# A change to a kernel

A Trainium2 kernel in raw Bass. Each change is traced through the code before it is run; then its result is given, and at the end why.

## The inputs

From the reference program:

~~~python
kernel_name = 'mk_seq_preln_d1_jaxref_r4_02b838'
_drawn_inputs = setup_inputs
def setup_inputs(seed: int=0):
    np.random.seed(seed)
    _w = jnp.asarray
    def _L0_attn_setup():
        import jax, jax.numpy as jnp
        import numpy as np
        NUM_HEADS = 16
        key = jax.random.key(seed)
        ks = jax.random.split(key, 4)
        B, S, D = (2, 512, 256)
        x = jax.random.normal(ks[0], (B, S, D), dtype=jnp.float32)
        W_exp = jax.random.normal(ks[1], (D, 3 * D), dtype=jnp.float32) * (1.0 / np.sqrt(D))
        b_exp = jnp.zeros((3 * D,), dtype=jnp.float32)
        W_comp = jax.random.normal(ks[2], (D, D), dtype=jnp.float32) * (1.0 / np.sqrt(D))
        b_comp = jnp.zeros((D,), dtype=jnp.float32)
        return {'x': x, 'W_exp': W_exp, 'b_exp': b_exp, 'W_comp': W_comp, 'b_comp': b_comp}
    _L0_attn_in = _L0_attn_setup()
    def _L0_ffn_setup():
        import jax, jax.numpy as jnp
        import numpy as np
        DIM = 256
        HIDDEN = 768
        SCALE = 1.0 / 127.0
        def _dequant(w_int, dtype):
            return w_int.astype(dtype) * jnp.asarray(SCALE, dtype)
        key = jax.random.key(seed)
        k_x, k_g, k_u, k_d = jax.random.split(key, 4)
        x = jax.random.normal(k_x, (4, 512, DIM), dtype=jnp.float32)
        w_gate = jax.random.randint(k_g, (HIDDEN, DIM), -127, 128, dtype=jnp.int32)
        w_up = jax.random.randint(k_u, (HIDDEN, DIM), -127, 128, dtype=jnp.int32)
        w_down = jax.random.randint(k_d, (DIM, HIDDEN), -127, 128, dtype=jnp.int32)
        return {'x': x, 'w_gate': w_gate, 'w_up': w_up, 'w_down': w_down}
    _L0_ffn_in = _L0_ffn_setup()
    _d = {'L0_attn_x': _L0_attn_in['x'], 'L0_attn_W_exp': _L0_attn_in['W_exp'], 'L0_attn_b_exp': _L0_attn_in['b_exp'], 'L0_attn_W_comp': _L0_attn_in['W_comp'], 'L0_attn_b_comp': _L0_attn_in['b_comp'], 'L0_ffn_w_gate': _L0_ffn_in['w_gate'], 'L0_ffn_w_up': _L0_ffn_in['w_up'], 'L0_ffn_w_down': _L0_ffn_in['w_down']}
    _x0 = _d['L0_attn_x']
    _d['L0_attn_x'] = jax.random.normal(jax.random.fold_in(jax.random.key(seed), 1), (2, 2048, 256), dtype=_x0.dtype)
    del _x0
    return _d
def setup_inputs(seed=0):
    import zlib
    import numpy as np
    out = dict(_drawn_inputs(seed))
    spreads = {'L0_attn_b_exp': (0.0, 0.1), 'L0_attn_b_comp': (0.0, 0.1)}
    factors = {}
    for name, (base, spread) in spreads.items():
        noise = np.random.default_rng([zlib.crc32(name.encode()), seed]).standard_normal(out[name].shape)
        drawn = base * np.exp(spread * noise) if base else spread * noise
        out[name] = jnp.asarray(drawn.astype(out[name].dtype))
    for name, factor in factors.items():
        out[name] = (out[name] * factor).astype(out[name].dtype)
    return out
~~~

## The kernel

This version passes the check below. Parts that the changes do not touch are left out, as marked.

~~~python
import concourse.bass as bass
from concourse import mybir
from contextlib import ExitStack
F32 = mybir.dt.float32
F32R = mybir.dt.float32r
I32 = mybir.dt.int32
ALU = mybir.AluOpType
ACT = mybir.ActivationFunctionType
AX = mybir.AxisListType
P = 128
B, S, D = 2, 2048, 256
H = 16
HD = D // H
TOK = B * S
FH = 768
EPS = 1e-5
SCALE = HD ** -0.5
W_SCALE = 1.0 / 127.0
CH = 512
NCH = TOK // CH
CT = CH // P
KD = D // P
QKT = 2 * D // P
VB = D * CT // CH
MF = FH // P
QC = S // CH
KT = S // P
# ... lines 28 to 41 stand in the diff
W_FIRST = 12
HB = 3
FREE = 1
def sbuf(nc, ctx, name, shape, dt=F32):
    return ctx.enter_context(nc.sbuf_tensor(name, shape, dt))
def wait_apart(eng, sem, count, passed):
    eng.wait_ge(sem, count)
    if not isinstance(count, int):
        eng.sem_inc(passed, 1)
def banks(nc, ctx, name, n):
    return [ctx.enter_context(nc.psum_tensor(f"{name}{i}", [P, CH], F32)) for i in range(n)]
class Operands:
    def __init__(self, nc, ctx, b):
        self.b = b
        self.q = sbuf(nc, ctx, f"q_sb{b}", [P, UH, S], F32R)
        self.k = sbuf(nc, ctx, f"k_sb{b}", [P, PAIRS, S], F32R)
        self.v = sbuf(nc, ctx, f"v_sb{b}", [P, KT, UH, VW])
        self.loaded = [ctx.enter_context(nc.semaphore(f"loaded{b}_{c}")) for c in range(QC)]
        self.v_loaded = [ctx.enter_context(nc.semaphore(f"v_loaded{b}_{c}")) for c in range(QC)]
    def load(self, sp, qk_scratch, v_scratch, g, c):
        b, here = self.b, slice(c * CH, (c + 1) * CH)
        toks = slice(b * S + c * CH, b * S + (c + 1) * CH)
# ... lines 64 to 78 stand in the diff
        w = sbuf(nc, ctx, "w", [P, KD, 3 * D])
        w_hi = sbuf(nc, ctx, "w_hi", [P, KD, 3 * D], F32R)
        w_lo = sbuf(nc, ctx, "w_lo", [P, KD, 3 * D], F32R)
        bqk = sbuf(nc, ctx, "bqk", [P, QKT])
        bv = sbuf(nc, ctx, "bv", [P, D])
        xt = sbuf(nc, ctx, "xt", [P, CT, D])
        xn = sbuf(nc, ctx, "xn", [P, CT, D])
        stats = sbuf(nc, ctx, "stats", [P, CT, 6])
        meanvar = sbuf(nc, ctx, "meanvar", [P, CT, 2])
        var_eps = sbuf(nc, ctx, "var_eps", [P, CT])
# ... lines 89 to 97 stand in the diff
        w_in, b_in, x_in = sem("w_in"), sem("b_in"), sem("x_in")
        ident_set, ident_made, exponent_set = sem("ident_set"), sem("ident_made"), sem("exponent_set")
        w_hi_done, w_lo_done = sem("w_hi_done"), sem("w_lo_done")
        stats_done, aggr_done, rstd_done, normed = sem("stats_done"), sem("aggr_done"), sem("rstd_done"), sem("normed")
# ... lines 102 to 109 stand in the diff
        def _(sp):
            def load_x(n):
                sp.dma_start(xt[:], x[bass.ds(n * CH, CH), :].rearrange("(t p) d -> p t d", p=P)).then_inc(x_in, 16)
            def store(n):
                for m in range(QKT):
                    sp.wait_ge(qk_lo_done, n * QKT + (m + 1 + QKT))
                    for part, half in enumerate((qk_hi, qk_lo)):
# ... lines 117 to 124 stand in the diff
            load_x(0)
            sp.dma_start(w[:], w_exp.rearrange("(k p) n -> p k n", p=P)).then_inc(w_in, 16)
            sp.dma_start(bqk[:], b_exp[0:2 * D].rearrange("(m p) -> p m", p=P),
                         allow_slow_non_contiguous=True).then_inc(b_in, 16)
            sp.dma_start(bv[:], b_exp[2 * D:3 * D].rearrange("(a d) -> a d", a=1).to_broadcast([P, D])).then_inc(b_in, 16)
            for n in range(2):
                sp.wait_ge(normed, (n + 1) * CT)
                load_x(n + 1)
            with sp.Fori(0, QC) as n:
                sp.wait_ge(normed, (n + 3) * CT)
                load_x(n + 3)
                store(n)
            for m in range(QKT):
                sp.wait_ge(qk_stored[m], QC * 32 + FREE)
# ... lines 139 to 158 stand in the diff
            pool.wait_ge(ident_set, 1)
            pool.affine_select(out=ident[:], in_=ident[:], compare_op=ALU.not_equal, fill=1.0, base=0,
                               pattern=[[-1, P]], channel_multiplier=1).then_inc(ident_made, 1)
            def inverse_deviation(n):
                wait_apart(pool, aggr_done, n * CT + CT, passed)
                pool.tensor_scalar(var_eps[:], meanvar[:, :, 1], EPS, None, ALU.add).then_inc(eps_added, 1)
                pool.wait_ge(eps_added, n + 1)
# ... lines 166 to 182 stand in the diff
        def _(act):
            def xT_high(n, b):
                for k in range(KD):
                    act.wait_ge(turned, n * KD + k + 1)
                    act.activation(xT_hi[:, b, k, :], t_ps[k][:], ACT.Copy).then_inc(xT_hi_done, 1)
            def qk_high(n):
                for m in range(QKT):
                    act.wait_ge(qk_full, n * QKT + m + 1)
                    act.wait_ge(qk_stored[m], n * 32 + FREE)
                    act.activation(qk_hi[:, m, :], qk_ps[m][:], ACT.Identity, bias=bqk[:, m:m + 1]
# ... lines 193 to 197 left out
            with act.Fori(0, NCH // 2 - 1) as i:
# ... lines 199 to 201 left out
            xT_high(NCH - 1, 1)
            qk_high(NCH - 2)
            qk_high(NCH - 1)
        @block.vector
        def _(dve):
            def norm(n):
                dve.wait_ge(x_in, n * 16 + 16)
                for t in range(CT):
                    dve.bn_stats(stats[:, t, :], xt[:, t, :]).then_inc(stats_done, 1)
                for t in range(CT):
                    wait_apart(dve, stats_done, n * CT + t + 1, passed)
                    dve.bn_aggr(meanvar[:, t, :], stats[:, t, :]).then_inc(aggr_done, 1)
                dve.wait_ge(rstd_done, n + 1)
# ... lines 215 to 221 left out
            def qkv_low(n):
                for m in range(QKT):
                    dve.wait_ge(qk_hi_done, n * QKT + m + 1)
                    dve.scalar_tensor_tensor(out=qk_lo[:, m, :], in0=qk_ps[m][:], scalar=bqk[:, m:m + 1],
                                             in1=qk_hi[:, m, :].bitcast(F32), op0=ALU.add, op1=ALU.subtract).then_inc(qk_lo_done, 1)
# ... lines 227 to 237 stand in the diff
            xT_low(0, 0)
            norm(1)
            with dve.Fori(0, NCH // 2 - 1) as i:
                for b in range(2):
# ... lines 242 to 244 left out
            xT_low(NCH - 1, 1)
            qkv_low(NCH - 2)
            qkv_low(NCH - 1)
        @block.tensor
        def _(pe):
            def turn(n):
# ... lines 251 to 253 left out
                for k in range(KD):
                    for t in range(CT):
                        mm = pe.transpose(t_ps[k][:, t * P:(t + 1) * P], xn[:, t, k * P:(k + 1) * P], ident[:])
                    mm.then_inc(turned, 1)
            terms = [(w_hi, xT_hi), (w_lo, xT_hi), (w_hi, xT_lo)]
            def project_chunk(n, b):
                pe.wait_ge(xT_lo_done, n * KD + KD)
                for m in range(QKT):
                    pe.wait_ge(qk_lo_done, n * QKT + (m + 1))
# ... lines 263 to 266 left out
                for t in range(CT):
                    if t % 2 == 0:
                        pe.wait_ge(v_done, n * 2 + (t // 2 + 1))
                    for i, (k, (wx, xx)) in enumerate([(k, t_) for k in range(KD) for t_ in terms]):
                        mm = pe.matmul(v_ps[t // 2][:, (t % 2) * D:(t % 2 + 1) * D], xx[:, b, k, t * P:(t + 1) * P],
                                       wx[:, k, 2 * D:3 * D], start=(i == 0), stop=(i == 3 * KD - 1))
                    if t % 2:
                        mm.then_inc(v_full, 1)
# ... lines 275 to 277 left out
            with pe.Fori(0, NCH // 2 - 1) as i:
# ... lines 279 to 281 left out
            turn(NCH - 1)
            project_chunk(NCH - 2, 0)
            project_chunk(NCH - 1, 1)
def maxima_events():
    steps = []
    for c in range(QC):
        events = []
        for t in range(CT):
            events += [("scores", c, t, (h,), x) for h in range(UH) for x in range(c)]
            n = {0: UH, 1: 2 if c else 1}.get(t, 1)
            events += [("scores", c, t, tuple(range(h, h + n)), c) for h in range(0, UH, n)]
        at = [len(events) * i // (CT * (c + 1)) for i in range(CT * (c + 1) + 1)]
        steps += [events[lo:hi] for lo, hi in zip(at, at[1:])]
    return steps
def ring_events(first, last):
    maxima = maxima_events()
    steps = []
    for i in range(JU):
        u, a = divmod(i + LEAD, JU)
        now = [] if last and u else [(u, e) for e in maxima[a]]
        for c in range(QC):
            end, start = STEPS_BEFORE[c + 1] + 1, STEPS_BEFORE[c] + 2
            if a == end % JU and not (last and u - end // JU > 0):
                now.append((u - end // JU, ("max_rows", c)))
            if i == start and not (first and c == 0):
                now.append((0 if c else -1, ("ctx_rows", (c - 1) % QC)))
        steps.append(now)
    return steps
def first_events():
# ... lines 311 to 322 stand in the diff
        ident_r = sbuf(nc, ctx, "ident_r", [P, P], F32R)
        part_max = sbuf(nc, ctx, "part_max", [P, 2, CT * UH, QC])
        row_max = sbuf(nc, ctx, "row_max", [P, 2, CT * UH])
        neg_max = sbuf(nc, ctx, "neg_max", [P, 2, CT * UH, 2])
# ... lines 327 to 333 stand in the diff
        room = probs[:].rearrange("p n e q -> p (n e q)")
        WN = MF * D
        w_int = [room[:, 0:WN].bitcast(I32), room[:, WN:2 * WN].bitcast(I32)]
# ... lines 337 to 343 stand in the diff
        ring_full, ring_free, passed = sem("ring_full"), sem("ring_free"), sem("passed1")
        max_done, max_hi_done, max_split = sem("max_done"), sem("max_hi_done"), sem("max_split")
# ... lines 346 to 352 stand in the diff
        last_events = sum(map(len, ring_events(False, True)))
        assert step_len % RING == 0 and sum(map(len, ring_events(True, False))) == step_len - 1
        NDIAG = CT * PAIRS
        before = STEPS_BEFORE
        ORDER = [(c, jj) for c in range(QC) for jj in range(CT * (c + 1))]
        LAG = 2
        SC, PC = PAIRS, PRING // PAIRS
# ... lines 360 to 363 left out
        def slot_base(first):
            return before_steps if first else before_steps - 1
        def in_step(unit, event, s, first=False, last=False):
            return ring_start(s) + ([e for now in ring_events(first, last) for e in now].index((unit, event)) + 1)
        def all_steps(eng, step):
            step(0, 0, True, False)
            with eng.Fori(0, UG - 1) as i:
                step(i, 1, False, False)
                step(i + 1, 0, False, False)
            step(UG - 1, 1, False, True)
        block = ctx.enter_context(nc.Block())
        @block.sync
        def _(sp):
            def place_max(b, c, through):
                sp.wait_ge(ring_free, through)
                for h in range(UH):
                    sp.dma_start(ops[b].q[ROWS:ROWSM, h, c * CH:(c + 1) * CH].bitcast(F32),
                                 max_rows[2 * h:2 * h + 2, c % 2, :].bitcast(F32)).then_inc(max_loaded[c % 2], 16)
            def store_ctx(i, b, c, through):
                wait_apart(sp, ring_free, through, passed)
                toks = slice(b * S + c * CH, b * S + (c + 1) * CH)
                to = ctx_scratch[toks, bass.ds(i * (UH * HD), UH * HD)].rearrange("(t p) f -> p t f", p=P)
                sp.dma_start(to, ctx_out[:, c % 2].rearrange("p (t h) d -> p t (h d)", h=UH)).then_inc(ctx_stored[c % 2], 16)
            def step(i, b, first, last):
                s = i * 2 + b
# ... lines 389 to 398 stand in the diff
                    if kind == "max_rows":
                        place_max(b ^ unit, c, in_step(unit, event, s, first, last))
                    if kind == "ctx_rows":
                        store_ctx(i + (b - 1 if unit else 0), b ^ -unit, c, in_step(unit, event, s, first, last))
                    if kind != "scores" and chunk < QC and not last:
                        ops[1 - b].load(sp, qk_scratch, v_scratch, i + b, chunk)
# ... lines 405 to 420 stand in the diff
            pool.wait_ge(mask_zero, 1)
            pool.affine_select(out=mask[:], in_=mask[:], compare_op=ALU.is_ge, fill=NEG,
                               base=0, pattern=[[-1, P]], channel_multiplier=1).then_inc(mask_made, 1)
            pool.wait_ge(mask_made, 1)
            for w in range(3):
                pool.wait_ge(w_in[w], 16)
                if w:
                    pool.wait_ge(w_rest, w)
                pool.tensor_copy(w_f32, w_int[w % 2]).then_inc(w_cast, 1)
                pool.wait_ge(w_rounded, w + 1)
                if w:
# ... lines 432 to 445 stand in the diff
                    for r in range(CT):
                        j = before[c] + CT * c + r
                        for pair in range(PAIRS):
                            n = PAIRS * j + pair
                            wait_apart(pool, probs_done, s * (PAIRS * JU) + (n + 1 + SC), passed)
                            at = probs[:, n % PRING, :, P * r:P * (r + 1)]
                            pool.affine_select(out=at, in_=at, compare_op=ALU.is_ge, fill=0.0, base=0,
# ... lines 453 to 455 left out
        def _(act):
            act.sem_inc(probs_done, SC)
            act.sem_inc(out_copied, FREE)
            for w in range(3):
# ... lines 460 to 463 left out
                for part, to in enumerate([(gu_hi, gu_lo), (gu_hi, gu_lo), (wd_hi, wd_lo)][w]):
                    to = to[:, w].rearrange("p k f -> p (k f)") if w < 2 else to[:].rearrange("p m d -> p (m d)")
                    for r in range(W_BANKS):
                        q = (2 * w + part) * W_BANKS + r
                        act.wait_ge(w_turned, q + 1)
                        act.activation(to[:, r * CH:(r + 1) * CH], score_banks[q % 4], ACT.Copy).then_inc(w_kept, 1)
            def copy_out(u, c):
                act.wait_ge(pv_done, u * JU + (before[c + 1] + PC))
                if not (isinstance(u, int) and u * QC + c < 2):
                    act.wait_ge(inv_done, u * QC + (c - 1))
                act.activation(ctxT[:, c % 2, :], out_ps[:], ACT.Copy).then_inc(out_copied, 1)
            def step(i, b, first, last):
                s = i * 2 + b
                for c, jj in ORDER:
                    j = before[c] + jj
                    lo = P * max(0, jj - CT * c)
                    for pair in range(PAIRS):
                        n = PAIRS * j + pair
                        act.wait_ge(scores_full, s * (PAIRS * JU) + (n + 1))
                        if pair == 0:
                            act.wait_ge(pv_done, s * JU + (j + 1))
                        act.activation(probs[:, n % PRING, :, lo:CH], score_ps[pair][:, :, lo:CH], ACT.Exp,
                                       scale=SCALE).then_inc(probs_done, 1)
                    if jj == LAG - 1 and not (first and c == 0):
                        copy_out(*((s, c - 1) if c else (s - 1, QC - 1)))
            act.wait_ge(w_turned, 6 * W_BANKS)
            all_steps(act, step)
            copy_out(2 * UG - 1, QC - 1)
        @block.vector
        def _(dve):
            def take(u, event, k, start):
                kind, c = event[0], event[1]
                bank = ring[k % RING]
                dve.wait_ge(ring_full, start + 1)
                if kind == "scores":
                    _, _, t, heads, x = event
                    n = P * (t + 1) if x == c else CH
                    at = t * UH + heads[0]
                    dve.tensor_reduce(part_max[:, c % 2, at:at + len(heads), x],
# ... lines 503 to 516 left out
                elif kind == "max_rows":
                    if not (isinstance(u, int) and u * QC + c < 2):
                        dve.wait_ge(max_loaded[c % 2], u * 128 + 64 * (c // 2))
                    dve.tensor_copy(max_rows[:, c % 2, :], bank[0:2 * UH, :]).then_inc(ring_free, 1)
                else:
                    rows = bank[:].rearrange("p (n w) -> p n w", w=VW)
                    dve.reciprocal(inv_sum[:, c % 2], rows[:, :, HD]).then_inc(inv_done, 1)
                    if not (isinstance(u, int) and u * QC + c < 2):
                        dve.wait_ge(ctx_stored[c % 2], u * 32 + 16 * (c // 2))
                    dve.wait_ge(inv_done, u * QC + (c + 1))
                    dve.tensor_tensor(ctx_out[:, c % 2], rows[:, :, 0:HD],
                                      inv_sum[:, c % 2, :, None].to_broadcast([P, CT * UH, HD]), ALU.mult).then_inc(ring_free, 1)
            dve.tensor_copy(ident_r[:], ident[:]).then_inc(mask_rounded, 1)
# ... lines 530 to 540 left out
        def _(pe):
            pe.sem_inc(pv_done, PC)
            def fill(u, b, event, k, start):
                kind, c = event[0], event[1]
# ... lines 545 to 558 left out
                elif kind == "max_rows":
                    pe.wait_ge(max_split, u * QC + (c + 1))
# ... lines 561 to 563 left out
                else:
                    pe.wait_ge(out_copied, u * QC + (c + 1 + FREE))
# ... lines 566 to 568 left out
            def scores(s, b, c, jj, pair):
                n = PAIRS * (before[c] + jj) + pair
                lo = P * max(0, jj - CT * c)
                pe.wait_ge(probs_done, s * (PAIRS * JU) + (n - PAIRS + 1 + SC))
# ... lines 573 to 576 left out
            def weigh(u, b, c, jj):
# ... lines 578 to 580 left out
                if diag == 0:
                    pe.wait_ge(ops[b].v_loaded[c], loads_of(u, b, V_LOADS))
                if jj == 0:
                    pe.wait_ge(out_copied, u * QC + (c + FREE))
                if diag >= 0:
                    pe.wait_ge(probs_masked, u * (QC * NDIAG) + (NDIAG * c + PAIRS * (diag + 1)))
                else:
                    pe.wait_ge(probs_done, u * (PAIRS * JU) + (PAIRS * (j + 1) + SC))
                for h in range(UH):
                    mm = pe.matmul(out_ps[VW * h:VW * (h + 1), lo:CH], ops[b].v[:, jj, h, :],
                                   probs[:, (PAIRS * j + h // 2) % PRING, h % 2, lo:CH],
                                   start=(jj == 0), stop=(jj == CT * (c + 1) - 1), skip_group_check=True)
                mm.then_inc(pv_done, 1)
            def loads_of(u, b, dmas):
                return u * (dmas // 2) + (dmas // 2) * (2 - b)
            def turn_weights(q):
# ... lines 597 to 601 left out
                for a in range(CT):
                    block_ = r * CT + a
                    at = (block_ % MF) * D + (block_ // MF) * P if w < 2 else (block_ % KD) * FH + (block_ // KD) * P
                    mm = pe.transpose(score_banks[q % 4][:, a * P:(a + 1) * P], (w_lo if part else w_hi)[:, at:at + P], ident[:])
# ... lines 606 to 608 left out
            for (c, jj), now in zip(ORDER, prologue):
                if jj == 0:
                    pe.wait_ge(ops[0].loaded[c], QK_LOADS)
# ... lines 612 to 618 left out
            def step(i, b, first, last):
                s = i * 2 + b
                pending = [] if first else [(s - 1, 1 - b, *ORDER[a - LAG]) for a in range(LAG)]
                k = 0
                def fills(events):
                    nonlocal k
                    for unit, event in events:
                        fill(s + unit, b ^ (unit == 1), event, slot_base(first) + k, ring_start(s) + k)
                        k += 1
                for j, ((c, jj), now) in enumerate(zip(ORDER, ring_events(first, last))):
                    ahead, a = divmod(j + LEAD, JU)
                    if ORDER[a][1] == 0 and not (last and ahead):
                        buffer = b ^ ahead
                        pe.wait_ge(ops[buffer].loaded[ORDER[a][0]], loads_of(s + ahead, buffer, QK_LOADS))
# ... lines 633 to 639 left out
                    if len(pending) > LAG:
                        weigh(*pending.pop(0))
                    fills(now[3:])
            all_steps(pe, step)
# ... lines 644 to 661 stand in the diff
        x1_kept = sbuf(nc, ctx, "x1_kept", [P, CT, D])
        stats = sbuf(nc, ctx, "stats2", [P, CT, 6])
        meanvar = sbuf(nc, ctx, "meanvar2", [P, CT, 2])
        var_eps = sbuf(nc, ctx, "var_eps2", [P, CT])
# ... lines 666 to 671 left out
        h_hi = sbuf(nc, ctx, "h_hi", [P, MF, CH], F32R)
        h_lo = sbuf(nc, ctx, "h_lo", [P, MF, CH], F32R)
        res = sbuf(nc, ctx, "res", [P, CT, D])
        t_ps = banks(nc, ctx, "turn_ps", 2)
# ... lines 676 to 684 stand in the diff
        eps_added, passed = sem("eps2_added"), sem("passed2")
        gu_full, silu_done, h_done = sem("gu_full"), sem("silu_done"), sem("h_done")
        h_hi_done, h_lo_done = sem("h_hi_done"), sem("h_lo_done")
        down_full, res_done, stored = sem("down_full"), sem("res_done"), sem("stored")
# ... lines 689 to 716 stand in the diff
            sp.wait_ge(stored, NCH * 16 + FREE)
        @block.gpsimd
        def _(pool):
            def inverse_deviation(n):
                wait_apart(pool, aggr_done, n * CT + CT, passed)
                pool.tensor_scalar(var_eps[:], meanvar[:, :, 1], EPS, None, ALU.add).then_inc(eps_added, 1)
                pool.wait_ge(eps_added, n + 1)
                pool.tensor_tensor(rstd[:], var_eps[:], minus_half[:], ALU.pow).then_inc(rstd_done, 1)
            def add_bias(n):
                pool.wait_ge(x_in, n * 16 + 16)
                if not isinstance(n, int) or n > 0:
                    pool.wait_ge(x1_done, n * 2)
                pool.tensor_tensor(xb[:], xr[:], bc[:, None, :].to_broadcast([P, CT, D]), ALU.add).then_inc(xb_done, 1)
            def keep(n):
                pool.wait_ge(x1_done, n * 2 + 2)
                if not isinstance(n, int) or n > 0:
                    wait_apart(pool, res_done, n * 2, passed)
                pool.tensor_copy(x1_kept[:], x1[:]).then_inc(x1_moved, 1)
            pool.wait_ge(bc_in, 16)
            add_bias(0)
            inverse_deviation(0)
            add_bias(1)
            keep(0)
            with pool.Fori(0, NCH - 2) as n:
                inverse_deviation(n + 1)
                add_bias(n + 2)
                keep(n + 1)
            inverse_deviation(NCH - 1)
            keep(NCH - 1)
        @block.scalar
        def _(act):
            def high(n, which, to):
                for k in range(KD):
                    act.wait_ge(turned, n * (2 * KD) + (which * KD + k + 1))
                    act.activation(to[:, k, :], t_ps[k][:], ACT.Copy).then_inc(hi_done, 1)
# ... lines 752 to 757 left out
            act.wait_ge(wc_in, 16)
            act.activation(wc_hi[:], wc[:], ACT.Copy).then_inc(wc_hi_done, 1)
            high(0, 0, cT_hi)
            high(0, 1, xT_hi)
            with act.Fori(0, NCH - 1) as n:
# ... lines 763 to 769 left out
            gate(NCH - 1, 0)
            for m in range(1, MF):
                gate(NCH - 1, m)
                hidden_high(NCH - 1, m - 1)
            hidden_high(NCH - 1, MF - 1)
        @block.vector
        def _(dve):
            def low(n, which, to, hi):
                for k in range(KD):
                    dve.wait_ge(hi_done, n * (2 * KD) + (which * KD + k + 1))
                    dve.tensor_tensor(to[:, k, :], t_ps[k][:], hi[:, k, :].bitcast(F32), ALU.subtract).then_inc(lo_done, 1)
            def residual(n):
                dve.wait_ge(xb_done, n + 1)
                if not isinstance(n, int) or n > 0:
                    dve.wait_ge(x1_moved, n)
                for i in range(2):
                    dve.wait_ge(y_full, n * 2 + i + 1)
                    dve.tensor_tensor(x1[:, 2 * i:2 * i + 2, :], y_ps[i][:].rearrange("p (t d) -> p t d", d=D),
                                      xb[:, 2 * i:2 * i + 2, :], ALU.add).then_inc(x1_done, 1)
            def norm(n):
# ... lines 790 to 792 left out
                for t in range(CT):
                    wait_apart(dve, stats_done, n * CT + t + 1, passed)
                    dve.bn_aggr(meanvar[:, t, :], stats[:, t, :]).then_inc(aggr_done, 1)
                dve.wait_ge(rstd_done, n + 1)
# ... lines 797 to 807 left out
            def result(n):
                dve.wait_ge(x1_moved, n + 1)
                dve.wait_ge(stored, n * 16 + FREE)
                for i in range(2):
                    dve.wait_ge(down_full, n * 2 + i + 1)
                    dve.scalar_tensor_tensor(out=res[:, 2 * i:2 * i + 2, :], in0=y_ps[i][:].rearrange("p (t d) -> p t d", d=D),
                                             scalar=W_SCALE, in1=x1_kept[:, 2 * i:2 * i + 2, :],
                                             op0=ALU.mult, op1=ALU.add).then_inc(res_done, 1)
            dve.sem_inc(h_lo_done, HB)
            dve.wait_ge(wc_hi_done, 1)
            dve.tensor_tensor(wc_lo[:], wc[:], wc_hi[:].bitcast(F32), ALU.subtract).then_inc(wc_lo_done, 1)
# ... lines 819 to 838 left out
            for m in range(1, MF):
                hidden(NCH - 1, m)
                hidden_low(NCH - 1, m - 1)
            hidden_low(NCH - 1, MF - 1)
            result(NCH - 1)
        @block.tensor
        def _(pe):
            def turn(n, which, src, ready, count):
                pe.wait_ge(ready, count)
                for k in range(KD):
                    for t in range(CT):
                        mm = pe.transpose(t_ps[k][:, t * P:(t + 1) * P], src[:, t, k * P:(k + 1) * P], ident[:])
                    mm.then_inc(turned, 1)
# ... lines 852 to 880 left out
            turn(0, 0, ctx_now, ctx_in, 16)
# ... lines 882 to 884 left out
            with pe.Fori(0, NCH - 1) as n:
                gate_up(n, 0)
                turn(n + 1, 0, ctx_now, ctx_in, n * 16 + 32)
# ... lines 888 to 892 left out
                turn(n + 1, 1, xn, normed, n * CT + 2 * CT)
                down(n)
            for m in range(MF):
                gate_up(NCH - 1, m)
# ... lines 897 to 903 stand in the diff
    with ExitStack() as ctx:
        ident = sbuf(nc, ctx, "ident", [P, P])
# ... lines 906 to 916 stand in the diff
    import numpy as np
    import concourse.bacc as bacc
    from concourse.bass_utils import run_bass_kernel_spmd
    nc = bacc.Bacc("TRN2", target_bir_lowering=False, num_devices=1)
    arrays, args = {}, []
    for name in _INS:
        a = np.ascontiguousarray(inputs[name])
        arrays[f"in_{name}"] = a
        args.append(nc.dram_tensor(f"in_{name}", a.shape, mybir.dt.from_np(a.dtype), kind="ExternalInput").ap())
    args.append(nc.dram_tensor("out_x", (B, S, D), F32, kind="ExternalOutput").ap())
# ... lines 927 to 929 left out
~~~

## The check

Each version is built for the chip and then run in the instruction-level simulator with its race detector on. The run must end, and the outputs must be finite and agree with the reference within bounds. A version can fail by a data race, a semaphore race, a deadlock, NaN or inf, wrong values, a read of memory that it has not written, or a refusal by the build. The simulator fills memory that was never written with NaN and refuses most reads of bytes that still belong to an earlier tile. The race detector takes semaphore waits and drains, with what follows from them, as order. Queue order serves between TensorE's matmuls and transposes, except in the row-tile case below; on another engine it does not order a compute instruction's write after an earlier compute instruction's read, whatever the distance. It also counts as data races, when nothing orders them, two engines on one PSUM bank and 32-partition quadrant, reads included; two matmuls from different row tiles of one tiling mode into one bank and quadrant; and two Pool instructions in which different Q7 cores both read or both write the same 16 partitions, the cores being counted from each operand's start partition. A wait on an engine's compute instruction covers its earlier compute instructions. Most reads of SBUF or PSUM bytes last written under another tensor's name are refused, padding included.

## Change 1, to the kernel above

~~~diff
--- before.py
+++ after.py
@@ -28,14 +28,14 @@
 UH = 4
 UG = H // UH
 PAIRS = UH // 2
-HALF = 3 * HD
-ROWS = PAIRS * HALF
+PAIR = 2 * HD
+ROWS = 3 * PAIR
 ROWSM = ROWS + 2
 VW = 32
 JU = sum(CT * (c + 1) for c in range(QC))
 STEPS_BEFORE = [sum(CT * (a + 1) for a in range(c)) for c in range(QC + 1)]
 LEAD = 20
-QK_LOADS, V_LOADS = 12 * 16, CT * 16
+QK_LOADS, V_LOADS = 9 * 16, 16
 PRING = 8
 RING = 3
 NEG = -1.0e30
@@ -64,15 +64,19 @@
         for r in range(3):
             for at, part in ((0, (0, 0, 1)[r]), (D, (0, 1, 0)[r])):
                 rows = qk_scratch[part, bass.ds(g * (UH * HD) + at, UH * HD), toks]
-                rows = rows.rearrange("(pair e r) t -> e r pair t", e=2, r=HD)
-                for e in range(2):
-                    to = slice(HALF * e + HD * r, HALF * e + HD * (r + 1))
-                    dst = self.k[to, :, here] if at else self.q[to, e:UH:2, here]
-                    sp.dma_start(dst.bitcast(F32), rows[e]).then_inc(self.loaded[c], 16)
-        for t in range(c * CT, (c + 1) * CT):
-            v = v_scratch[b * S + t * P:b * S + (t + 1) * P, bass.ds(g * (UH * HD), UH * HD)]
-            sp.dma_start(self.v[:, t, :, 0:HD], v.rearrange("p (h d) -> p h d", h=UH)).then_inc(self.v_loaded[c], 16)
-def project(nc, x, w_exp, b_exp, qk_scratch, v_scratch, unit0, ident, minus_half):
+                if at:
+                    sp.dma_start(self.k[PAIR * r:PAIR * (r + 1), :, here].bitcast(F32),
+                                 rows.rearrange("(pair r) t -> r pair t", r=PAIR)).then_inc(self.loaded[c], 16)
+                else:
+                    rows = rows.rearrange("(pair e r) t -> e r pair t", e=2, r=HD)
+                    for e in range(2):
+                        row = PAIR * r + HD * e
+                        sp.dma_start(self.q[row:row + HD, e:UH:2, here].bitcast(F32), rows[e]).then_inc(self.loaded[c], 16)
+        sp.dma_start(self.v[:, c * CT:(c + 1) * CT].rearrange("p t h d -> p t (h d)"),
+                     v_scratch[toks, bass.ds(g * (UH * VW), UH * VW)].rearrange("(t p) f -> p t f", p=P)
+                     ).then_inc(self.v_loaded[c], 16)
+def project(nc, x, w_exp, b_exp, qk_scratch, v_scratch, qk_stored, v_stored, units, ident, minus_half):
+    unit0, unit1 = units
     with ExitStack() as ctx:
         def sem(name):
             return ctx.enter_context(nc.semaphore(name))
@@ -89,9 +93,9 @@
         rstd = sbuf(nc, ctx, "rstd", [P, CT])
         xT_hi = sbuf(nc, ctx, "xT_hi", [P, 2, KD, CH], F32R)
         xT_lo = sbuf(nc, ctx, "xT_lo", [P, 2, KD, CH], F32R)
-        qk_hi = sbuf(nc, ctx, "qk_hi", [P, QKT, CH], F32R)
-        qk_lo = sbuf(nc, ctx, "qk_lo", [P, QKT, CH], F32R)
-        vs = sbuf(nc, ctx, "vs", [P, CT, D])
+        qk_hi = unit1.q[:, 0, :].rearrange("p (m t) -> p m t", m=QKT)
+        qk_lo = unit1.q[:, 1, :].rearrange("p (m t) -> p m t", m=QKT)
+        vs = unit1.v[:].rearrange("p t h w -> p (t h w)").rearrange("p (t h w) -> p t h w", t=CT, h=H)
         t_ps = banks(nc, ctx, "xT_ps", KD)
         qk_ps = banks(nc, ctx, "qk_ps", QKT)
         v_ps = banks(nc, ctx, "v_ps", VB)
@@ -102,8 +106,7 @@
         eps_added, passed = sem("eps_added"), sem("passed")
         turned, xT_hi_done, xT_lo_done = sem("turned"), sem("xT_hi_done"), sem("xT_lo_done")
         qk_full, qk_hi_done, qk_lo_done = sem("qk_full"), sem("qk_hi_done"), sem("qk_lo_done")
-        qk_stored = [sem(f"qk_stored{m}") for m in range(QKT)]
-        v_full, v_done, v_stored = sem("v_full"), sem("v_done"), sem("v_stored")
+        v_full, v_done = sem("v_full"), sem("v_done")
         q_zero, k_ones, v_zero, v_ones = sem("q_zero0"), sem("k_ones0"), sem("v_zero0"), sem("v_ones0")
         block = ctx.enter_context(nc.Block())
         @block.sync
@@ -117,8 +120,8 @@
                         sp.dma_start(qk_scratch[part, m * P:(m + 1) * P, bass.ds(n * CH, CH)],
                                      half[:, m, :].bitcast(F32)).then_inc(qk_stored[m], 16)
                 sp.wait_ge(v_done, n * 2 + (2 + VB))
-                sp.dma_start(v_scratch[bass.ds(n * CH, CH), :].rearrange("(t p) d -> p t d", p=P),
-                             vs[:]).then_inc(v_stored, 16)
+                sp.dma_start(v_scratch[bass.ds(n * CH, CH), :].rearrange("(t p) f -> p t f", p=P),
+                             vs.rearrange("p t h w -> p t (h w)")).then_inc(v_stored, 16)
             for m in range(QKT):
                 sp.sem_inc(qk_stored[m], FREE)
             sp.sem_inc(v_stored, FREE)
@@ -139,20 +142,13 @@
             sp.wait_ge(v_stored, QC * 16 + FREE)
             sp.wait_ge(q_zero, UH)
             sp.wait_ge(k_ones, 1)
-            sp.wait_ge(v_ones, 1)
             sp.wait_ge(normed, (NCH - 1) * CT)
             load_x(NCH - 1)
-            store(QC)
-            unit0.load(sp, qk_scratch, v_scratch, 0, 0)
-            unit0.load(sp, qk_scratch, v_scratch, 0, 1)
-            store(QC + 1)
-            unit0.load(sp, qk_scratch, v_scratch, 0, 2)
+            for c in range(2):
+                store(QC + c)
+                unit0.load(sp, qk_scratch, v_scratch, 0, c)
             store(QC + 2)
-            unit0.load(sp, qk_scratch, v_scratch, 0, 3)
             store(QC + 3)
-            for m in range(QKT):
-                sp.wait_ge(qk_stored[m], NCH * 32 + FREE)
-            sp.wait_ge(v_stored, NCH * 16 + FREE)
         @block.gpsimd
         def _(pool):
             pool.memset(ident[:], 0.0).then_inc(ident_set, 1)
@@ -166,17 +162,20 @@
                 pool.tensor_tensor(rstd[:], var_eps[:], minus_half[:], ALU.pow).then_inc(rstd_done, 1)
             pool.memset(minus_half[:], -0.5).then_inc(exponent_set, 1)
             pool.wait_ge(exponent_set, 1)
-            for n in range(QC):
+            pool.memset(vs, 0.0).then_inc(v_zero, 1)
+            pool.wait_ge(v_zero, 1)
+            pool.memset(vs[:, :, :, HD:HD + 1], 1.0).then_inc(v_ones, 1)
+            pool.wait_ge(v_ones, 1)
+            for n in range(2):
                 inverse_deviation(n)
-                pool.memset(unit0.q[0:ROWS, n].bitcast(F32), 0.0).then_inc(q_zero, 1)
-                if n == QC - 2:
-                    pool.memset(unit0.v[:], 0.0).then_inc(v_zero, 1)
-            pool.wait_ge(v_zero, 1)
-            pool.memset(unit0.v[:, :, :, HD:HD + 1], 1.0).then_inc(v_ones, 1)
+                for h in range(2 * n, 2 * n + 2):
+                    pool.memset(unit0.q[0:ROWS, h].bitcast(F32), 0.0).then_inc(q_zero, 1)
+            inverse_deviation(2)
             pool.wait_ge(q_zero, UH)
-            pool.wait_ge(v_ones, 1)
+            pool.wait_ge(rstd_done, 3)
             pool.memset(unit0.k[ROWS:ROWSM].bitcast(F32), 1.0).then_inc(k_ones, 1)
             pool.wait_ge(k_ones, 1)
+            inverse_deviation(3)
             with pool.Fori(0, NCH - QC) as n:
                 inverse_deviation(n + QC)
         @block.scalar
@@ -227,11 +226,13 @@
                 dve.wait_ge(v_stored, n * 16 + FREE)
                 for i in range(2):
                     dve.wait_ge(v_full, n * 2 + i + 1)
-                    dve.tensor_tensor(vs[:, 2 * i:2 * i + 2, :], v_ps[i][:].rearrange("p (t d) -> p t d", d=D),
-                                      bv[:, None, :].to_broadcast([P, 2, D]), ALU.add).then_inc(v_done, 1)
+                    dve.tensor_tensor(vs[:, 2 * i:2 * i + 2, :, 0:HD], v_ps[i][:].rearrange("p (t h d) -> p t h d", h=H, d=HD),
+                                      bv[:, None, :].to_broadcast([P, 2, D]).rearrange("p t (h d) -> p t h d", d=HD),
+                                      ALU.add).then_inc(v_done, 1)
             dve.sem_inc(qk_lo_done, QKT)
             dve.sem_inc(v_done, VB)
             norm(0)
+            dve.wait_ge(v_ones, 1)
             dve.wait_ge(w_hi_done, 1)
             dve.tensor_tensor(w_lo[:], w[:], w_hi[:].bitcast(F32), ALU.subtract).then_inc(w_lo_done, 1)
             dve.wait_ge(b_in, 32)
@@ -311,12 +312,12 @@
     maxima = maxima_events()
     return [[(0, e) for e in maxima[a]] + [(0, ("max_rows", c)) for c in range(QC) if a == STEPS_BEFORE[c + 1] + 1]
             for a in range(LEAD)]
-def attend(nc, qk_scratch, v_scratch, ctx_scratch, w_gate, w_up, w_down, weights, unit0, ident):
+def attend(nc, qk_scratch, v_scratch, qk_stored, v_stored, ctx_scratch, ctx_out, ctx_stored, w_gate, w_up, w_down,
+           weights, ops, ident, load_next):
     with ExitStack() as ctx:
         def sem(name):
             return ctx.enter_context(nc.semaphore(name))
         gu_hi, gu_lo, wd_hi, wd_lo = weights
-        ops = [unit0, Operands(nc, ctx, 1)]
         probs = sbuf(nc, ctx, "probs", [P, PRING, 2, CH])
         mask = sbuf(nc, ctx, "mask", [P, P])
         mask_r = sbuf(nc, ctx, "mask_r", [P, P], F32R)
@@ -327,7 +328,6 @@
         max_rows = sbuf(nc, ctx, "max_rows", [2 * UH, 2, CH], F32R)
         ctxT = sbuf(nc, ctx, "ctxT", [P, 2, CH])
         inv_sum = sbuf(nc, ctx, "inv_sum", [P, 2, CT * UH])
-        ctx_out = sbuf(nc, ctx, "ctx_out", [P, 2, CT * UH, HD])
         ring = banks(nc, ctx, "ring", RING)
         score_ps = [ctx.enter_context(nc.psum_tensor(f"score_ps{p}", [P, 2, CH], F32)) for p in range(PAIRS)]
         out_ps = banks(nc, ctx, "out_ps", 1)[0]
@@ -337,7 +337,7 @@
         w_f32, w_hi, w_lo = [room[:, (2 + i) * WN:(3 + i) * WN] for i in range(3)]
         W_BANKS = WN // CH
         score_banks = [score_ps[q // 2][:, q % 2, :] for q in range(2 * PAIRS)]
-        q_zero, k_ones, v_zero, v_ones = sem("q_zero1"), sem("k_ones1"), sem("v_zero1"), sem("v_ones1")
+        q_zero, k_ones = sem("q_zero1"), sem("k_ones1")
         mask_zero, mask_made, mask_rounded = sem("mask_zero"), sem("mask_made"), sem("mask_rounded")
         w_in = [sem(f"w_in{i}") for i in range(3)]
         w_cast, w_rounded, w_rest, w_turned, w_kept = [sem(n) for n in ("w_cast", "w_rounded", "w_rest", "w_turned", "w_kept")]
@@ -346,7 +346,6 @@
         max_loaded = [sem(f"max_loaded{i}") for i in range(2)]
         scores_full, probs_done, probs_masked = sem("scores_full"), sem("probs_done"), sem("probs_masked")
         pv_done, out_copied, inv_done = sem("pv_done"), sem("out_copied"), sem("inv_done")
-        ctx_stored = [sem(f"ctx_stored{i}") for i in range(2)]
         prologue = first_events()
         before_steps = sum(map(len, prologue))
         step_len = sum(map(len, ring_events(False, False)))
@@ -389,10 +388,8 @@
                 if first:
                     sp.wait_ge(q_zero, 1)
                     sp.wait_ge(k_ones, 1)
-                    sp.wait_ge(v_ones, 1)
-                else:
-                    if not last:
-                        wait_apart(sp, pv_done, s * JU + PC, passed)
+                elif not last:
+                    wait_apart(sp, pv_done, s * JU + PC, passed)
                 chunk = 0
                 for unit, event in (e for now in ring_events(first, last) for e in now):
                     kind, c = event[0], event[1]
@@ -405,16 +402,22 @@
                         chunk += 1
             sp.dma_start(w_int[0].rearrange("p (m d) -> p m d", m=MF), w_gate.rearrange("(m p) d -> p m d", p=P)).then_inc(w_in[0], 16)
             sp.dma_start(w_int[1].rearrange("p (m d) -> p m d", m=MF), w_up.rearrange("(m p) d -> p m d", p=P)).then_inc(w_in[1], 16)
+            for c in range(2, QC):
+                ops[0].load(sp, qk_scratch, v_scratch, 0, c)
             sp.wait_ge(w_cast, 1)
             sp.dma_start(w_int[0].rearrange("p (k f) -> p k f", k=KD), w_down.rearrange("(k p) f -> p k f", p=P)).then_inc(w_in[2], 16)
             flat = [e for now in prologue for e in now]
             for k, (unit, event) in enumerate(flat):
                 if event[0] == "max_rows":
                     place_max(0, event[1], k + 1)
+            for m in range(QKT):
+                sp.wait_ge(qk_stored[m], NCH * 32 + FREE)
+            sp.wait_ge(v_stored, NCH * 16 + FREE)
             all_steps(sp, step)
+            for i in range(2):
+                sp.wait_ge(ctx_stored[i], 16 * sum(c % 2 == i for c in range(B * UG * QC - 1)))
+            load_next(sp)
             store_ctx(UG - 1, 1, QC - 1, ring_start(2 * UG - 1) + last_events + 1)
-            for i in range(2):
-                sp.wait_ge(ctx_stored[i], B * UG * QC * 8)
         @block.gpsimd
         def _(pool):
             pool.memset(mask[:], 0.0).then_inc(mask_zero, 1)
@@ -432,14 +435,12 @@
                     pool.wait_ge(w_turned, 2 * W_BANKS * w)
                 pool.tensor_tensor(w_lo, w_f32, w_hi, ALU.subtract).then_inc(w_rest, 1)
             pool.wait_ge(w_rest, 3)
+            for m in range(QKT):
+                pool.wait_ge(qk_stored[m], NCH * 32 + FREE)
             pool.memset(ops[1].q[0:ROWS].bitcast(F32), 0.0).then_inc(q_zero, 1)
             pool.wait_ge(q_zero, 1)
             pool.memset(ops[1].k[ROWS:ROWSM].bitcast(F32), 1.0).then_inc(k_ones, 1)
             pool.wait_ge(k_ones, 1)
-            pool.memset(ops[1].v[:], 0.0).then_inc(v_zero, 1)
-            pool.wait_ge(v_zero, 1)
-            pool.memset(ops[1].v[:, :, :, HD:HD + 1], 1.0).then_inc(v_ones, 1)
-            pool.wait_ge(v_ones, 1)
             def step(i, b, first, last):
                 s = i * 2 + b
                 for c in range(QC):
@@ -644,18 +645,35 @@
             for a in range(LAG):
                 weigh(2 * UG - 1, 1, *ORDER[a - LAG])
             fill(2 * UG - 1, 1, ("ctx_rows", QC - 1), slot_base(False) + last_events, ring_start(2 * UG - 1) + last_events)
-def feed(nc, x, w_comp, b_comp, out, ctx_scratch, weights, ident, minus_half):
+class FirstLoads:
+    def __init__(self, nc, ctx, x, w_comp, b_comp, ctx_scratch):
+        self.wc = sbuf(nc, ctx, "wc", [P, KD, D])
+        self.bc = sbuf(nc, ctx, "bc", [P, D])
+        self.xr = sbuf(nc, ctx, "xr", [P, CT, D])
+        self.ctx_now = sbuf(nc, ctx, "ctx_now", [P, CT, D])
+        self.wc_in, self.bc_in, self.x_in, self.ctx_in = [
+            ctx.enter_context(nc.semaphore(name)) for name in ("wc_in", "bc_in", "x2_in", "ctx_in")]
+        self.x, self.w_comp, self.b_comp, self.ctx_scratch = x, w_comp, b_comp, ctx_scratch
+    def load_x(self, sp, n):
+        sp.dma_start(self.xr[:], self.x[bass.ds(n * CH, CH), :].rearrange("(t p) d -> p t d", p=P)).then_inc(self.x_in, 16)
+    def load_ctx(self, sp, n):
+        sp.dma_start(self.ctx_now[:], self.ctx_scratch[bass.ds(n * CH, CH), :].rearrange("(t p) d -> p t d", p=P)
+                     ).then_inc(self.ctx_in, 16)
+    def start(self, sp):
+        sp.dma_start(self.wc[:], self.w_comp.rearrange("(k p) n -> p k n", p=P)).then_inc(self.wc_in, 16)
+        self.load_ctx(sp, 0)
+        self.load_x(sp, 0)
+        sp.dma_start(self.bc[:], self.b_comp.rearrange("(a d) -> a d", a=1).to_broadcast([P, D])).then_inc(self.bc_in, 16)
+def feed(nc, first, out, ctx_stored, weights, ident, minus_half):
     with ExitStack() as ctx:
         def sem(name):
             return ctx.enter_context(nc.semaphore(name))
+        wc, bc, xr, ctx_now = first.wc, first.bc, first.xr, first.ctx_now
+        wc_in, bc_in, x_in, ctx_in = first.wc_in, first.bc_in, first.x_in, first.ctx_in
         gu_hi, gu_lo, wd_hi, wd_lo = weights
-        wc = sbuf(nc, ctx, "wc", [P, KD, D])
         wc_hi = sbuf(nc, ctx, "wc_hi", [P, KD, D], F32R)
         wc_lo = sbuf(nc, ctx, "wc_lo", [P, KD, D], F32R)
-        bc = sbuf(nc, ctx, "bc", [P, D])
-        xr = sbuf(nc, ctx, "xr", [P, CT, D])
         xb = sbuf(nc, ctx, "xb", [P, CT, D])
-        ctx_now = sbuf(nc, ctx, "ctx_now", [P, CT, D])
         cT_hi = sbuf(nc, ctx, "cT_hi", [P, KD, CH], F32R)
         cT_lo = sbuf(nc, ctx, "cT_lo", [P, KD, CH], F32R)
         x1 = sbuf(nc, ctx, "x1", [P, CT, D])
@@ -676,9 +694,8 @@
         y_ps = banks(nc, ctx, "y_ps", 2)
         g_ps = banks(nc, ctx, "g_ps", 2)
         u_ps = banks(nc, ctx, "u_ps", 2)
-        wc_in, bc_in, x_in = sem("wc_in"), sem("bc_in"), sem("x2_in")
         wc_hi_done, wc_lo_done = sem("wc_hi_done"), sem("wc_lo_done")
-        ctx_in, xb_done, x1_moved = sem("ctx_in"), sem("xb_done"), sem("x1_moved")
+        xb_done, x1_moved = sem("xb_done"), sem("x1_moved")
         turned, hi_done, lo_done = sem("turned2"), sem("hi_done"), sem("lo_done")
         y_full, x1_done = sem("y_full"), sem("x1_done")
         stats_done, aggr_done, rstd_done, normed = sem("stats2_done"), sem("aggr2_done"), sem("rstd2_done"), sem("normed2")
@@ -689,28 +706,23 @@
         block = ctx.enter_context(nc.Block())
         @block.sync
         def _(sp):
-            def load_x(n):
-                sp.dma_start(xr[:], x[bass.ds(n * CH, CH), :].rearrange("(t p) d -> p t d", p=P)).then_inc(x_in, 16)
             def store(n):
                 sp.wait_ge(res_done, n * 2 + 2)
                 sp.dma_start(out[bass.ds(n * CH, CH), :].rearrange("(t p) d -> p t d", p=P), res[:]).then_inc(stored, 16)
-            def load_ctx(n):
-                sp.dma_start(ctx_now[:], ctx_scratch[bass.ds(n * CH, CH), :].rearrange("(t p) d -> p t d", p=P)
-                             ).then_inc(ctx_in, 16)
+            def load(n):
+                sp.wait_ge(turned, n * (2 * KD) - KD)
+                first.load_ctx(sp, n)
+                sp.wait_ge(xb_done, n)
+                first.load_x(sp, n)
             sp.sem_inc(stored, FREE)
-            load_ctx(0)
-            sp.dma_start(wc[:], w_comp.rearrange("(k p) n -> p k n", p=P)).then_inc(wc_in, 16)
-            load_x(0)
-            sp.dma_start(bc[:], b_comp.rearrange("(a d) -> a d", a=1).to_broadcast([P, D])).then_inc(bc_in, 16)
-            sp.wait_ge(turned, KD)
-            load_ctx(1)
-            sp.wait_ge(xb_done, 1)
-            load_x(1)
-            with sp.Fori(0, NCH - 2) as n:
-                sp.wait_ge(turned, n * (2 * KD) + 3 * KD)
-                load_ctx(n + 2)
-                sp.wait_ge(xb_done, n + 2)
-                load_x(n + 2)
+            load(1)
+            with sp.Fori(0, QC - 2) as n:
+                load(n + 2)
+                store(n)
+            for i in range(2):
+                sp.wait_ge(ctx_stored[i], B * UG * QC * 8)
+            with sp.Fori(QC - 2, NCH - 2) as n:
+                load(n + 2)
                 store(n)
             store(NCH - 2)
             store(NCH - 1)
@@ -897,7 +909,7 @@
             down(NCH - 1)
 def layer(nc, x, w_exp, b_exp, w_comp, b_comp, w_gate, w_up, w_down, out):
     qk_scratch = nc.dram_tensor("qk_scratch", [2, 2 * D, TOK], F32, kind="Internal").ap()
-    v_scratch = nc.dram_tensor("v_scratch", [TOK, D], F32, kind="Internal").ap()
+    v_scratch = nc.dram_tensor("v_scratch", [TOK, H * VW], F32, kind="Internal").ap()
     ctx_scratch = nc.dram_tensor("ctx_scratch", [TOK, D], F32, kind="Internal").ap()
     x2d = x.rearrange("b s d -> (b s) d")
     out2d = out.rearrange("b s d -> (b s) d")
@@ -906,11 +918,17 @@
         minus_half = sbuf(nc, ctx, "minus_half", [P, CT])
         weights = (sbuf(nc, ctx, "gu_hi", [P, 2, KD, FH], F32R), sbuf(nc, ctx, "gu_lo", [P, 2, KD, FH], F32R),
                    sbuf(nc, ctx, "wd_hi", [P, MF, D], F32R), sbuf(nc, ctx, "wd_lo", [P, MF, D], F32R))
+        first = FirstLoads(nc, ctx, x2d, w_comp, b_comp, ctx_scratch)
+        ctx_out = sbuf(nc, ctx, "ctx_out", [P, 2, CT * UH, HD])
+        ctx_stored = [ctx.enter_context(nc.semaphore(f"ctx_stored{i}")) for i in range(2)]
         with ExitStack() as inner:
-            unit0 = Operands(nc, inner, 0)
-            project(nc, x2d, w_exp, b_exp, qk_scratch, v_scratch, unit0, ident, minus_half)
-            attend(nc, qk_scratch, v_scratch, ctx_scratch, w_gate, w_up, w_down, weights, unit0, ident)
-        feed(nc, x2d, w_comp, b_comp, out2d, ctx_scratch, weights, ident, minus_half)
+            units = [Operands(nc, inner, b) for b in range(B)]
+            qk_stored = [inner.enter_context(nc.semaphore(f"qk_stored{m}")) for m in range(QKT)]
+            v_stored = inner.enter_context(nc.semaphore("v_stored"))
+            project(nc, x2d, w_exp, b_exp, qk_scratch, v_scratch, qk_stored, v_stored, units, ident, minus_half)
+            attend(nc, qk_scratch, v_scratch, qk_stored, v_stored, ctx_scratch, ctx_out, ctx_stored,
+                   w_gate, w_up, w_down, weights, units, ident, first.start)
+        feed(nc, first, out2d, ctx_stored, weights, ident, minus_half)
 _INS = ["L0_attn_x", "L0_attn_W_exp", "L0_attn_b_exp", "L0_attn_W_comp", "L0_attn_b_comp",
         "L0_ffn_w_gate", "L0_ffn_w_up", "L0_ffn_w_down"]
 def kernel(**inputs):
~~~

### Trace

**Step 1. The hunks in order.**
- Constants: HALF becomes PAIR=32, ROWS=3*32=96 (formerly 2*48=96), QK_LOADS 144, V_LOADS 16.
- `Operands.load`: new q/k partition layout, one v DMA at full VW width.
- `project`: `qk_hi`, `qk_lo` and `vs` become views of `unit1.q` and `unit1.v`; `qk_stored` and `v_stored` come from outside.
- `project` SP: v store is 512 wide, only chunks 0 and 1 of unit 0 are loaded, and the final store waits go.
- `project` Pool: zeros and ones go to `vs`, not `unit0.v`; memset order changes. DVE waits `v_ones` and writes 16 of every 32 columns.
- `attend`: `ops`, `ctx_out` and `ctx_stored` come from outside. Loads for c=2,3 and the store waits move in, v memsets go, and `load_next` precedes the last ctx store.
- `feed`: first loads are prefetched, and the `ctx_stored` wait sits between two loops.
- `layer`: wider `v_scratch`, both units allocated early.

**Step 2. Do the new operand rows match?** q of parity e goes to rows 32r+16e..+16; k goes to rows 32r..32r+32 from `(pair r)` with r=32. Head 2p is k rows 0..15 of the block and head 2p+1 is rows 16..31. q has the same rows, with the other head's rows zero. Each chunk issues 3*(1+2)=9 DMAs, so 144. `loads_of`: 72*(u+2-b) gives 144 at (0,0), 144 at (1,1), 288 at (2,0). For v, 8*(u+2-b) gives 16, 16, 32 with one DMA each. The counts agree.

**Step 3. Shapes of the views.** `unit1.q[:, 0, :]` has 2048 = 4*512 elements. `unit1.v` has 16*4*32=2048 = 4*16*32. The tensors stay q_sb1 and v_sb1, so later accesses use the name that wrote the bytes. The DVE add has out [P,2,16,16], in0 2*16*16=512 columns of one bank, and bias broadcast over t: three free dims each, one PSUM input. Column h*16+d lands in head h. The load takes `g*(UH*VW)`, four heads of 32, matching the (h w) order.

**Step 4. Who writes columns 16..31 before the v store reads them?** Pool does `memset(vs, 0.0)`, waits `v_zero`, sets column 16 to one, and increments `v_ones`. DVE has `dve.wait_ge(v_ones, 1)` before its first v add. SP waits `v_done`, n*2+(2+VB), so its read follows both memsets. DVE never rewrites columns 16..31, so the ones last through all eight chunks. The removed SP wait on `v_ones` is covered by this chain. `unit0.v` needs no memset: the load writes all 32 columns of every token tile.

**Step 5. Pool instructions across cores.** The k memset starts at partition 96, so core 0 writes where core 6 writes for full tiles. Before it stand `wait_ge(q_zero, UH)` and `wait_ge(rstd_done, 3)`; the latter covers the last tensor_tensor of `inverse_deviation(2)` and everything earlier. `k_ones` is waited before `inverse_deviation(3)`. q_zero receives 2+2=4. Could this stall? The k memset needs only norms 0..2; norm 3's deviation follows with nothing on Pool waiting for SP. In `attend`, `w_rest` 3, then q, then k, each is waited on. Closed.

**Step 6. Space, in bytes per partition.** Outer: weights 12288*2+6144*2=36864; ident 512; minus_half 16; first loads 2048+1024+4096+4096=11264; ctx_out 2048. Sum 50704. Two units: 2*(32768+16384+8192)=114688, giving 165392. Project: w three times 18432, bqk 16, bv 1024, xt and xn 8192, stats 96, meanvar 32, var_eps and rstd 32, xT 16384; sum 44208. Total 209600. Attend: probs 32768, mask, mask_r, ident_r and part_max 2048, row_max 128, neg_max 256, max_rows 4096, ctxT 4096, inv_sum 128; sum 43520, total 208912. The Trainium skill's SBUF page gives 224 KiB less a 16 KiB descriptor scratch, 212992. The margin is about 3,200, more than rounding a dozen small tensors costs.

**Step 7. DMAs left in flight at the end of `project`.** Stores of chunks 4..7 read `unit1.q`/`.v`, which outlive the block. Next writers: Pool's q memset waits all `qk_stored[m]` at 8*32+1=257. SP's `place_max` and loads into `ops[1]` come in `all_steps`, after SP waits 257 and `v_stored` 129. Those waits also order the reads of scratch for b=1. Unit 0 loads read tokens 0..2047, covered by `QC*32+FREE`=129 and `v_stored` 65; chunks 4..7 are disjoint. c=2,3 loads are issued before `w_cast` is waited for, so the PE prologue, which needs c up to 2 at LEAD=20, can be fed. No removed wait is left uncovered.

**Step 8. The prefetch before the last ctx store.** Total ctx stores are 32; the steps issue 3+7*4=31. The wait is 16*16=256 for i=0 and 15*16=240 for i=1, exactly what has been issued on each. No later increment is in flight, so 240 means all fifteen landed. `load_ctx(0)` reads tokens 0..511, finished. The last store is u=7, c=3: tokens 3584..4095, chunk 7, from `ctx_out`, which is now outer. Destinations wc, bc, xr and ctx_now are outer and have no earlier users.

**Step 9. `feed` loops.** `load(n)` waits turned n*4-2: load(1) at 2, load(2) at 6, load(7) at 26. The old value n*4+6 for load(n+2) is the same. First loop loads 2,3 and stores 0,1. Then `ctx_stored` 256 on both. Second loop n=2..5 loads 4..7 and stores 2..5; then 6 and 7. Chunks 1..3 belong to b=0, whose last store (s=6, c=3) is issued in step 7 and is among the 31. Chunk 7 is read only after 256. The loads and stores keep their old order, and the new `ctx_stored` wait needs nothing from the other engines in `feed`, so no cycle forms.

**Step 10. Leftover names.** No printed line outside the removed ones uses `HALF`, or `x` and `ctx_scratch` in `feed`; unseen lines are not judged. `v_zero`/`v_ones` in `attend` were used only by removed lines.

**Step 11. Weighing.** No fault was found. The riskiest access is Pool's memset of `ops[1].q` over bytes that store DMAs may still be reading; `pool.wait_ge(qk_stored[m], NCH * 32 + FREE)` closes it. Next is the tight margin of about 3,200 bytes in `project`. The forecast is that the version will pass.

Verdict before the run: it passes the check (chance of passing: 87 in 100).

### Result

The version passed the check.

## Why change 1 passed

A near version failed with a data race:

~~~text
RaceCondition: Serialization hazard (Pool instruction with Q7 core 6 writing SBUF partitions 96-111 then Pool instruction with Q7 core 0 writing SBUF partitions 96-111): the earlier instruction is Pool instruction #20 and engine Pool is only synchronized with Pool instructions through #19 when the current instruction issues; two Q7 cores both reading, or both writing, the same 16 SBUF partitions at the same time can corrupt data and hang the Pool engine (seen on trn2 hardware). Make the Pool engine wait for the earlier instruction's completion before it issues the current one.
Earlier instruction:
[cut]
~~~

From that version to this one:

~~~diff
--- before.py
+++ after.py
@@ -173,4 +173,5 @@
             inverse_deviation(2)
             pool.wait_ge(q_zero, UH)
+            pool.wait_ge(rstd_done, 3)
             pool.memset(unit0.k[ROWS:ROWSM].bitcast(F32), 1.0).then_inc(k_ones, 1)
             pool.wait_ge(k_ones, 1)
~~~

The tightest place is Pool's `pool.memset(unit0.k[ROWS:ROWSM].bitcast(F32), 1.0)`. It starts at partition 96, so its cores are counted from there and core 0 writes partitions 96-111. Full-height Pool writes reach those partitions with core 6.

The kernel before the change had `pool.wait_ge(v_ones, 1)` just before this memset. The `v_ones` memset came after all four `inverse_deviation` calls, so that wait covered them. The change moves the `v_ones` work ahead of the deviations. `pool.wait_ge(q_zero, UH)` reaches only the last q memset, and `inverse_deviation(2)` comes after it. Inside that call `eps_added` is waited on, but the closing `pool.tensor_tensor(rstd[:], ...)` is not.

`pool.wait_ge(rstd_done, 3)` closes exactly this. The near version lacks only that line. Its message has core 6, then core 0, both writing partitions 96-111, with Pool synchronized only through #19. Pool instruction #20 is likely the rstd `tensor_tensor`; the message as printed does not name the operands.

The deciding rule comes from the message: two Q7 cores must not both write the same 16 partitions unordered. The GPSIMD page of the Trainium skill supports it, since consecutive Pool instructions are no barrier between cores. After the memset, `pool.wait_ge(k_ones, 1)` protects the next deviation.

On a chip. No chip run of this version is shown, and a pass in the simulator leaves that open.

The trace in hindsight. The forecast was right. Step 5 decided it: it set core 0 against core 6 at partition 96 and named `wait_ge(rstd_done, 3)` as covering the last tensor_tensor of `inverse_deviation(2)`. The recounts hold: 209600 and 208912 bytes against about 208 KiB, 144 and 16 for the loads, 31 context stores giving 256 and 240, and `turned` at 2, 6 and 26. Step 11 ranked the `ops[1].q` memset as riskiest, while the near run shows that the k memset was one line from failing. The pass settles the space doubt of step 6 for this build, and the in-flight stores of step 7 for the simulator. Step 10 left unseen lines unjudged.

To carry over. When Pool work is reordered and a wait before a memset at a nonzero start partition is dropped, list every earlier Pool instruction on those partitions and check that a remaining wait or drain covers the last one, since other cores serve those that start at another partition.
